# A change to a kernel

A Trainium2 kernel in raw Bass. Each change is traced through the code before it is run; then its result is given, and at the end why.

## The inputs

From the reference program:

~~~python
kernel_name = 'mk_adj_preln_d4_adj_r2_f3cd3f'
~~~

The reference program's inputs, by name, type and shape:

~~~text
x: float32 [2048, 512]
adj: float32 [2048, 2048]
L0_gnn_W_seq: float32 [512, 512]
L0_gnn_a1: float32 [32]
L0_gnn_a2: float32 [32]
L0_gnn_W_out: float32 [512, 512]
L0_gnn_b_out: float32 [512]
L1_gnn_W1: float32 [512, 64]
L1_gnn_W2: float32 [64, 64]
L1_gnn_W3: float32 [512, 64]
L1_gnn_U1_0: float32 [512, 512]
L1_gnn_U1_1: float32 [512, 512]
L1_gnn_U2_0: float32 [512, 512]
L1_gnn_U2_1: float32 [512, 512]
L1_gnn_gamma: float32 [512]
L1_gnn_beta: float32 [512]
L2_gnn_W: float32 [8, 512, 64]
L2_gnn_a1: float32 [8, 64]
L2_gnn_a2: float32 [8, 64]
L2_gnn_W1: float32 [256, 512]
L2_gnn_b1: float32 [256]
L2_gnn_W2: float32 [128, 256]
L2_gnn_b2: float32 [128]
L2_gnn_W3: float32 [256, 128]
L2_gnn_b3: float32 [256]
L2_gnn_W4: float32 [512, 256]
L2_gnn_b4: float32 [512]
L3_gnn_W_q: float32 [512, 512]
L3_gnn_b_q: float32 [512]
L3_gnn_W_k: float32 [512, 512]
L3_gnn_b_k: float32 [512]
L3_gnn_W_v: float32 [512, 512]
L3_gnn_b_v: float32 [512]
~~~

## The kernel

This version passes the check below. Parts that the changes do not touch are left out, as marked.

~~~python
from contextlib import ExitStack
import numpy as np
import concourse.bass as bass
from concourse import mybir
F32 = mybir.dt.float32
BF16 = mybir.dt.bfloat16
ALU = mybir.AluOpType
ACT = mybir.ActivationFunctionType
AX = mybir.AxisListType
N = 2048
D = 512
P = 128
NT = N // P
KC = D // P
# ... lines 15 to 54 left out
def cols(t, width):
    return bass.ds(t * width, width)
# ... lines 57 to 84 left out
def constants(pr, c):
    nc = pr.nc
    with pr.stage():
# ... lines 88 to 90 left out
        def _(pool):
            nc.gpsimd.memset(c["id32"][:], 0.0).then_inc(filled, 1)
# ... lines 93 to 97 left out
            for m in (c["id32"], c["id16"]):
                nc.gpsimd.affine_select(out=m[:], in_=m[:], compare_op=ALU.not_equal, fill=1.0, base=0,
                                        pattern=[[-1, P]], channel_multiplier=1)
def transpose_adjacency(pr, c, adj, adjT_dram):
    nc = pr.nc
    adjT = c["adjT"]
    with pr.stage():
# ... lines 105 to 109 left out
        turn_done = pr.sem("turn_done")
# ... lines 111 to 143 left out
        def _(act):
            act.sem_inc(kept, 2)
            with act.Fori(0, NT // 2) as i:
                for u in range(2):
                    act.wait_ge(turn_done, 2 * i + u + 3)
                    nc.scalar.copy(adjT[:, :, cols(2 * i + u, P)], turned[u][:]).then_inc(kept, 1)
# ... lines 150 to 165 left out
def norm_and_turn(pr, c, x_dram, h_dram=None):
# ... lines 167 to 176 left out
    turn_done, hT_done = pr.sem("turn_done"), pr.sem("hT_done")
# ... lines 178 to 209 left out
    def pe_turn(pe, i, u):
        pe.wait_ge(h_done, 2 * i + u + 3)
        pe.wait_ge(hT_done, 2 * i + u + 2)
        for k in range(KC):
            ins = nc.tensor.transpose(turned[:, k, :], h[u][:, k * P:(k + 1) * P], c["id32"][:])
        ins.then_inc(turn_done, 1)
    def act_hT(act, i, u, hT_used):
        act.wait_ge(turn_done, 2 * i + u + 3)
        act.wait_ge(hT_used, 2 * i + u + 1)
        nc.scalar.copy(hT[u][:], turned[:]).then_inc(hT_done, 1)
    f.update(x=x, h=h, hT=hT, h_done=h_done, turn_done=turn_done, hT_done=hT_done, std_done=std_done,
             load=load, dve_stats=dve_stats, dve_norm=dve_norm, act_std=act_std, pe_turn=pe_turn, act_hT=act_hT)
    return f
def heads_project(pr, c, x_dram, w, a1, a2, seq_dram, scores, H, DH):
    nc = pr.nc
    with pr.stage():
# ... lines 226 to 237 left out
        def _(sp):
            sp.dma_start(wsb[:], w.rearrange("(k p) n -> p k n", p=P)).then_inc(w_loaded, 16)
            for v, a in enumerate((a1, a2)):
# ... lines 241 to 273 left out
            pe.sem_inc(f["turn_done"], 2)
# ... lines 275 to 286 left out
        def _(act):
            act.sem_inc(f["hT_done"], 2)
            act.sem_inc(seq_done, 2)
            def copy_out(i, u):
# ... lines 291 to 294 left out
                nc.scalar.copy(seq[u][:], proj[u][:]).then_inc(seq_done, 1)
            in_chunks(act, 1, lambda q: f["act_std"](act, q), lambda i, u: f["act_hT"](act, i, u, proj_done), copy_out)
STEEP = 2.0 ** 60
def heads_factors(pr, c, scores, fac, arow_dram, H):
    nc = pr.nc
    with pr.stage():
# ... lines 301 to 306 left out
        turn_done, rows_done, stored = pr.sem("turn_done"), pr.sem("rows_done"), pr.sem("stored")
# ... lines 308 to 327 left out
        def _(pe):
            for t in range(NT):
                ins = nc.tensor.transpose(turned[:, t, :], scores[:, 0, t, :], c["id32"][:])
            ins.then_inc(turn_done, 1)
        @block.scalar
        def _(act):
            act.wait_ge(order, 4)
            nc.scalar.activation(fac[:, 0], work[0][:], ACT.Exp)
            nc.scalar.activation(fac[:, 1], work[0][:], ACT.Exp, scale=0.2)
            nc.scalar.activation(fac[:, 2], work[2][:], ACT.Exp, scale=0.8)
            nc.scalar.activation(fac[:, 3], work[1][:], ACT.Exp, scale=-0.8)
            act.wait_ge(turn_done, 1)
            nc.scalar.copy(rows[:], turned[:].rearrange("h t p -> h (t p)")).then_inc(rows_done, 1)
# ... lines 341 to 345 left out
def heads_attend(pr, c, fac, seq_dram, arow_dram, hid_dram, H, DH, g, HG):
# ... lines 347 to 353 left out
    with pr.stage():
        R = pr.sb("R", [P, NT, PARTS, HG * 2 * W], BF16)
        T = pr.sb("T", [P, NT, HG, W])
        with ExitStack() as split:
# ... lines 358 to 365 left out
            with nc.Block() as block:
# ... lines 367 to 397 left out
                def _(act):
                    act.sem_inc(T_done, HALF)
                    with act.Fori(0, NT // 4) as i:
                        for pair in ((0, 1), (2, 3)):
                            for p in range(PARTS):
                                for b in pair:
                                    act.wait_ge(rest_done[b], i * STEPS + 2 + p)
                                    nc.scalar.copy(R[:, 4 * i + b, p, :], rest[b][:].rearrange("p h v w -> p (h v w)")) \
                                        .then_inc(hi_done[b], 1)
                    with act.Fori(0, NT // HALF) as half:
                        for k in range(HALF):
                            act.wait_ge(total_done, half * HALF + k + 1)
                            nc.scalar.copy(T[:, HALF * half + k].rearrange("p h w -> p (h w)"), total[k][:]).then_inc(T_done, 1)
# ... lines 411 to 434 left out
        S = pr.sb("S", [P, NT, 2, W])
# ... lines 436 to 536 left out
        def _(act):
            def raw(h, u, js):
                for j in js:
                    if j in BY_ACT:
                        act.wait_ge(mask_used, h * NT + j + 1)
                        nc.scalar.activation(M[j % NM][:], arow[u][:], ACT.Relu,
                                             bias=fac[:, 5, j, bass.ds(h0 + h, 1)], scale=STEEP).then_inc(raw_done, 1)
# ... lines 544 to 548 left out
            def copy_sums(h):
                act.wait_ge(mixed, h)
                for k in range(banks):
                    n = min(per, NT - k * per)
                    act.wait_ge(sums_done, h * banks + k + 1)
                    nc.scalar.copy(S[:, k * per:k * per + n], acc[k][:, 0:n]).then_inc(sums_read, 1)
# ... lines 555 to 574 left out
def heads_out(pr, c, hid_dram, x_dram, out_dram, w, brow):
    nc = pr.nc
    with pr.stage():
# ... lines 578 to 586 left out
        turn_done, hT_done, prod_done, low_done, e_done, out_done, order, order2 = (
            pr.sem(n) for n in ("turn_done", "hT_done", "prod_done", "low_done", "e_done", "out_done", "order", "order_sum"))
# ... lines 589 to 610 left out
        def _(pe):
# ... lines 612 to 614 left out
            def turn(i, u):
                pe.wait_ge(hid_loaded[u], 16 * i + 16)
                pe.wait_ge(hT_done, 2 * i + u + 2)
                for k in range(KC):
                    ins = nc.tensor.transpose(turned[:, k, :], hid[u][:, k * P:(k + 1) * P], c["id32"][:])
# ... lines 620 to 629 left out
        def _(act):
            act.sem_inc(hT_done, 2)
            act.sem_inc(e_done, 2)
            def copy_out(i, u):
                act.wait_ge(turn_done, 2 * i + u + 3)
                act.wait_ge(prod_done, 2 * i + u + 1)
                nc.scalar.copy(hT[u][:], turned[:]).then_inc(hT_done, 1)
# ... lines 637 to 664 left out
def features_keys(pr, c, x_dram, h_dram, w1, w2, w3, QW, K):
    nc = pr.nc
    with pr.stage():
        f = norm_and_turn(pr, c, x_dram)
        w1s, w3s, w2s = pr.sb("w1", [P, KC, 64]), pr.sb("w3", [P, KC, 64]), pr.sb("w2", [64, 64])
        qT = pr.sb("qT", [64, P])
# ... lines 671 to 674 left out
        kq_done, q_done, qw_done, copied = (pr.sem(n) for n in ("kq_done", "q_done", "qw_done", "copied"))
        block = pr.block()
        @block.sync
        def _(sp):
            sp.dma_start(w1s[:], w1.rearrange("(k p) n -> p k n", p=P)).then_inc(w_loaded, 16)
            sp.dma_start(w3s[:], w3.rearrange("(k p) n -> p k n", p=P)).then_inc(w_loaded, 16)
# ... lines 681 to 696 left out
        def _(pe):
            pe.sem_inc(f["turn_done"], 2)
            pe.sem_inc(kq_done, 2)
            pe.wait_ge(w_loaded, 48)
            def product(i, u):
                t = 2 * i + u
                pe.wait_ge(f["hT_done"], t + 3)
                pe.wait_ge(copied, t)
                for v, ws in enumerate((w3s, w1s)):
                    for k in range(KC):
                        ins = nc.tensor.matmul(kq[:, v, :], ws[:, k, :], f["hT"][u][:, k, :],
                                               start=(k == 0), stop=(k == KC - 1))
                ins.then_inc(kq_done, 1)
                pe.wait_ge(q_done, t + 1)
                pr.passed(pe)
                nc.tensor.matmul(qw[:], w2s[:], qT[:], start=True, stop=True).then_inc(qw_done, 1)
            one_ahead(pe, lambda i, u: f["pe_turn"](pe, i, u), product)
        @block.scalar
        def _(act):
            act.sem_inc(f["hT_done"], 2)
            def copy_out(i, u):
                t = 2 * i + u
                act.wait_ge(kq_done, t + 3)
                nc.scalar.copy(qT[:], kq[:, 1, :]).then_inc(q_done, 1)
                nc.scalar.copy(K[:, cols(t, P)], kq[:, 0, :])
                act.wait_ge(qw_done, t + 1)
                nc.scalar.copy(QW[:, cols(t, P)], qw[:]).then_inc(copied, 1)
            in_chunks(act, 1, lambda q: f["act_std"](act, q), lambda i, u: f["act_hT"](act, i, u, kq_done), copy_out)
def walk(pr, c, s, xf_dram, xf_new, z_dram, z_new, u1):
    nc = pr.nc
    adjT = c["adjT"]
    with pr.stage():
        XP = pr.sb("XP", [P, NT, PARTS, D], BF16)
        with ExitStack() as split:
            rest = [split.enter_context(nc.sbuf_tensor(f"rest{b}_{pr.n}", [P, D], F32)) for b in range(4)]
            loaded, rest_done, cast_done = ([pr.sem(f"{n}{b}") for b in range(4)] for n in ("loaded", "rest_done", "cast_done"))
            with nc.Block() as block:
# ... lines 734 to 751 left out
                def _(act):
                    with act.Fori(0, NT // 4) as i:
                        for pair in ((0, 1), (2, 3)):
                            for p in range(PARTS):
                                for b in pair:
# ... lines 757 to 760 left out
                                    nc.scalar.copy(XP[:, 4 * i + b, p, :], rest[b][:]).then_inc(cast_done[b], 1)
        usb = pr.sb("u1", [P, KC, D])
        xf, z, new, zo = ([pr.sb(f"{n}{u}", [P, D]) for u in range(2)] for n in ("xf", "z", "new", "zo"))
        nT = [pr.sb(f"nT{u}", [P, KC, P]) for u in range(2)]
        inv = [pr.sb(f"inv{u}", [P, 1]) for u in range(2)]
# ... lines 766 to 772 left out
        acc_done, new_done, turn_done, nT_done, prod_done, z_done, order = (
            pr.sem(n) for n in ("acc_done", "new_done", "turn_done", "nT_done", "prod_done", "z_done", "order_walk"))
        block = pr.block()
        @block.sync
        def _(sp):
            sp.dma_start(usb[:], u1.rearrange("(k p) n -> p k n", p=P)).then_inc(u_loaded, 16)
            tile_loads(pr, [(xf, lambda t: xf_dram[cols(t, P), :], xf_loaded),
                            (z, lambda t: z_dram[cols(t, P), :], z_loaded)])(sp, [new_done, z_done])
        @block.gpsimd
        def _(pool):
            with pool.Fori(0, NT // 2) as i:
                for u in range(2):
                    t = 2 * i + u
                    pool.wait_ge(new_done, t + 3)
                    pool.dma_start(xf_new[cols(t, P), :], new[u][:]).then_inc(n_stored[u], 16)
# ... lines 788 to 794 left out
        def _(pe):
            def product(t, u):
                pe.wait_ge(new_done, t + 1)
# ... lines 798 to 804 left out
            def project(t, u):
                pe.wait_ge(new_done, t + 3)
                pe.wait_ge(nT_done, t + 2)
                for k in range(KC):
                    ins = nc.tensor.transpose(turned[:, k, :], new[u][:, k * P:(k + 1) * P], c["id32"][:])
                ins.then_inc(turn_done, 1)
                pe.wait_ge(nT_done, t + 3)
                pe.wait_ge(z_done, t + 2)
                for k in range(KC):
                    ins = nc.tensor.matmul(prod[:], nT[u][:, k, :], usb[:, k, :], start=(k == 0), stop=(k == KC - 1))
                ins.then_inc(prod_done, 1)
            pe.sem_inc(turn_done, 2)
            pe.sem_inc(prod_done, 2)
            pe.wait_ge(u_loaded, 16)
            product(0, 0)
            with pe.Fori(0, NT // 2 - 1) as i:
                for u in range(2):
                    product(2 * i + u + 1, 1 - u)
                    project(2 * i + u, u)
            product(NT - 1, 1)
            project(NT - 2, 0)
            project(NT - 1, 1)
        @block.scalar
        def _(act):
            act.sem_inc(nT_done, 2)
            with act.Fori(0, NT // 2) as i:
                for u in range(2):
                    t = 2 * i + u
                    act.wait_ge(turn_done, t + 3)
                    act.wait_ge(prod_done, t + 1)
                    nc.scalar.copy(nT[u][:], turned[:]).then_inc(nT_done, 1)
        @block.vector
        def _(dve):
            dve.sem_inc(new_done, 2)
            dve.sem_inc(z_done, 2)
            with dve.Fori(0, NT // 2) as i:
                for u in range(2):
                    t = 2 * i + u
                    link = Link(dve, order, t * 3)
                    dve.wait_ge(acc_done, t + 1)
                    link(nc.vector.tensor_scalar(inv[u][:], deg[u][:, 0:1], 1.0, 1e-12, ALU.add, ALU.max))
                    link(nc.vector.reciprocal(inv[u][:], inv[u][:]))
                    dve.wait_ge(xf_loaded[u], 16 * i + 16)
                    dve.wait_ge(n_stored[u], 16 * i)
                    dve.wait_ge(turn_done, t + 1)
                    link(nc.vector.tensor_tensor(new[u][:], acc[u][:], xf[u][:], ALU.add))
                    nc.vector.tensor_scalar(new[u][:], new[u][:], inv[u][:, 0:1], None, ALU.mult).then_inc(new_done, 1)
                    dve.wait_ge(prod_done, t + 3)
                    dve.wait_ge(z_loaded[u], 16 * i + 16)
                    dve.wait_ge(z_stored[u], 16 * i)
                    nc.vector.tensor_tensor(zo[u][:], prod[:], z[u][:], ALU.add).then_inc(z_done, 1)
P_TOP = 0.9
ALL = 24
WIDTH = 9.94
def top_attention(pr, c, first, last, xa_dram, xa_new, z_dram, z_new, u2, QW, K, w1, w2, w3, QWn, Kn):
    nc = pr.nc
    G = 4
    NG = NT // G
    with pr.stage():
        Xa = pr.sb("Xa", [P, NT, D])
        E = [pr.sb(f"E{u}", [P, G, N]) for u in range(2)]
        below = [pr.sb(f"below{u}", [P, N]) for u in range(2)]
        junk = [below[k // 2][:].bitcast(BF16)[:, (k % 2) * N:(k % 2 + 1) * N] for k in range(4)]
        WT = [pr.sb(f"WT{u}", [P, NT, P]) for u in range(2)]
        usb = pr.sb("u2", [P, KC, D])
        w1s, w3s, w2s = pr.sb("w1", [P, KC, 64]), pr.sb("w3", [P, KC, 64]), pr.sb("w2", [64, 64])
        qs = [pr.sb(f"qs{u}", [64, P]) for u in range(G)]
        qT = pr.sb("qT", [64, P])
        ratio = pr.sb("ratio", [P, ALL])
        mx, nmx, S, goal, lo, th, F, hit, kept, low_sum, unres, thr = (
            pr.sb(n, [P, G]) for n in ("mx", "nmx", "S", "goal", "lo", "th", "F", "hit", "kept", "low_sum", "unres", "thr"))
        inv = [pr.sb(f"inv{u}", [P, G]) for u in range(2)]
        top8, sum8a, sum8b, in8 = (pr.sb(n, [P, G, 8]) for n in ("top8", "sum8a", "sum8b", "in8"))
        flag, flagT = pr.sb("flag", [P, 32]), pr.sb("flagT", [P, 32])
        flag1, flag4 = pr.sb("flag1", [P, 1]), pr.sb("flag4", [1, 4])
        flagi = pr.sb("flagi", [1, 1], mybir.dt.int32)
        z, zo, new, ys = ([pr.sb(f"{n}{u}", [P, D]) for u in range(2)] for n in ("z", "zo", "new", "ys"))
        nT = pr.sb("nT", [P, KC, P])
        zps = pr.ps("zps", [P, N])
        tw = [pr.ps(f"tw{u}", [P, 4, P]) for u in range(2)]
        o = pr.ps("o", [P, D])
        y = pr.ps("y", [P, D])
        w_loaded, x_loaded, steps_set = pr.sem("w_loaded"), pr.sem("x_loaded"), pr.sem("steps_set")
        z_loaded, n_stored, z_stored = ([pr.sem(f"{n}{u}") for u in range(2)] for n in ("z_loaded", "n_stored", "z_stored"))
        (qs_done, logits_done, logits_kept, max_done, exp_done, masked, inv_done, order, order2, order3, order4, turn_done, quad_done,
         pv_done, new_done, y_done, ys_done, z_done, kq_done, q_done, qw_done, copied) = (pr.sem(n) for n in (
# ... lines 891 to 897 stand in the diff
            with eng.Fori(0, NG // 2 - 1) as i:
                ahead(2 * i + 1, 1)
                behind(2 * i, 0)
                ahead(2 * i + 2, 0)
                behind(2 * i + 1, 1)
            ahead(NG - 1, 1)
            behind(NG - 2, 0)
            behind(NG - 1, 1)
        @block.sync
        def _(sp):
            sp.dma_start(w1s[:], w1.rearrange("(k p) n -> p k n", p=P)).then_inc(w_loaded, 16)
            sp.dma_start(w3s[:], w3.rearrange("(k p) n -> p k n", p=P)).then_inc(w_loaded, 16)
            sp.dma_start(w2s[:], w2).then_inc(w_loaded, 16)
            sp.dma_start(usb[:], u2.rearrange("(k p) n -> p k n", p=P)).then_inc(w_loaded, 16)
            sp.dma_start(Xa[:], xa_dram.rearrange("(t p) n -> p t n", p=P)).then_inc(x_loaded, 16)
            tile_loads(pr, [(z, lambda t: z_dram[cols(t, P), :], z_loaded)])(sp, [z_done])
        @block.gpsimd
        def _(pool):
            for k in range(ALL):
                ins = nc.gpsimd.memset(ratio[:, k:k + 1], float(np.exp(WIDTH / 2 ** (k + 1))))
            nc.gpsimd.memset(flag[:], 0.0).then_inc(steps_set, 1)
            pool.sem_inc(z_done, 2)
            with pool.Fori(0, NT // 2) as i:
                for u in range(2):
                    t = 2 * i + u
                    pool.wait_ge(new_done, t + 3)
                    pool.dma_start(xa_new[cols(t, P), :], new[u][:]).then_inc(n_stored[u], 16)
                    pool.wait_ge(ys_done, t + 3)
                    pool.wait_ge(z_loaded[u], 16 * i + 16)
                    pool.wait_ge(z_stored[u], 16 * i)
                    nc.gpsimd.tensor_tensor(zo[u][:], ys[u][:], z[u][:], ALU.add).then_inc(z_done, 1)
                    pool.wait_ge(z_done, t + 3)
                    pr.passed(pool)
                    pool.dma_start(z_new[cols(t, P), :], zo[u][:]).then_inc(z_stored[u], 16)
            for u in range(2):
                pool.wait_ge(n_stored[u], 16 * (NT // 2))
                pool.wait_ge(z_stored[u], 16 * (NT // 2))
        @block.tensor
        def _(pe):
            def logits(g, v):
                for u in range(G):
                    t = G * g + u
                    pe.wait_ge(qs_done, t + 1)
                    pe.wait_ge(logits_kept, t)
                    for n in range(4):
# ... lines 943 to 979 stand in the diff
            pe.wait_ge(w_loaded, 64)
            pe.wait_ge(x_loaded, 16)
            in_groups(pe, logits, values)
        @block.scalar
        def _(act):
            def keep_logits(g, v):
                for u in range(G):
                    nc.scalar.copy(qs[u][:], QW[:, cols(G * g + u, P)]).then_inc(qs_done, 1)
                for u in range(G):
                    t = G * g + u
                    act.wait_ge(logits_done, t + 1)
                    nc.scalar.copy(E[v][:, u, :], zps[:]).then_inc(logits_kept, 1)
            def exps(g, v):
                for u in range(G):
                    t = G * g + u
# ... lines 995 to 1022 stand in the diff
            act.sem_inc(new_done, 2)
            act.sem_inc(ys_done, 2)
            keep_logits(0, 0)
            exps(0, 0)
            with act.Fori(0, NG // 2 - 1) as i:
                keep_logits(2 * i + 1, 1)
                exps(2 * i + 1, 1)
                serve(2 * i, 0)
                keep_logits(2 * i + 2, 0)
                exps(2 * i + 2, 0)
                serve(2 * i + 1, 1)
            keep_logits(NG - 1, 1)
            exps(NG - 1, 1)
            serve(NG - 2, 0)
            serve(NG - 1, 1)
        @block.vector
        def _(dve):
            def halve(Ev, k, link):
                link(nc.vector.tensor_scalar(th[:], lo[:], ratio[:, bass.ds(k, 1)], None, ALU.mult))
                for u in range(G):
                    ins = nc.vector.scalar_tensor_tensor(out=junk[u], in0=Ev[:, u, :], scalar=th[:, u:u + 1],
                                                         in1=Ev[:, u, :], op0=ALU.is_ge, op1=ALU.mult,
                                                         accum_out=F[:, u:u + 1])
                link(ins)
                link(nc.vector.tensor_tensor(hit[:], F[:], goal[:], ALU.is_ge))
                link(nc.vector.tensor_tensor(hit[:], hit[:], th[:], ALU.mult))
                link(nc.vector.tensor_tensor(lo[:], lo[:], hit[:], ALU.max))
            def bracket_end(halvings):
                return nc.vector.tensor_scalar(th[:], lo[:], float(np.exp(WIDTH / 2 ** halvings)) * (1 + 1e-6), None, ALU.mult)
            def single_out(Ev, link):
                for u in range(G):
                    link(nc.vector.scalar_tensor_tensor(out=below[u % 2][:], in0=Ev[:, u, :], scalar=th[:, u:u + 1],
                                                        in1=Ev[:, u, :], op0=ALU.is_lt, op1=ALU.mult,
                                                        accum_out=low_sum[:, u:u + 1]))
                    pr.passed(dve)
                    link(nc.vector.max(top8[:, u, :], below[u % 2][:]))
                link(nc.vector.tensor_copy(sum8a[:, :, 0:1], top8[:, :, 0:1]))
                link(nc.vector.tensor_tensor(sum8a[:, :, 1:8], top8[:, :, 1:8], top8[:, :, 0:7], ALU.add))
                link(nc.vector.tensor_copy(sum8b[:, :, 0:2], sum8a[:, :, 0:2]))
                link(nc.vector.tensor_tensor(sum8b[:, :, 2:8], sum8a[:, :, 2:8], sum8a[:, :, 0:6], ALU.add))
                link(nc.vector.tensor_copy(sum8a[:, :, 0:4], sum8b[:, :, 0:4]))
                link(nc.vector.tensor_tensor(sum8a[:, :, 4:8], sum8b[:, :, 4:8], sum8b[:, :, 0:4], ALU.add))
                link(nc.vector.tensor_tensor(F[:], goal[:], S[:], ALU.subtract))
                link(nc.vector.tensor_tensor(F[:], F[:], low_sum[:], ALU.add))
                link(nc.vector.tensor_tensor(in8[:], sum8a[:], F[:].unsqueeze(2).broadcast_to([P, G, 8]), ALU.is_lt))
                link(nc.vector.tensor_copy(unres[:].unsqueeze(2), in8[:, :, 7:8]))
                link(nc.vector.tensor_scalar(in8[:, :, 0:7], in8[:, :, 0:7], -4.0, 4.0, ALU.mult, ALU.add))
                link(nc.vector.tensor_tensor(sum8b[:, :, 1:8], in8[:, :, 0:7], top8[:, :, 1:8], ALU.max))
                link(nc.vector.tensor_copy(sum8b[:, :, 0:1], top8[:, :, 0:1]))
                link(nc.vector.tensor_reduce(thr[:], sum8b[:], AX.X, ALU.min))
                link(nc.vector.tensor_scalar(F[:], F[:], 0.0, None, ALU.is_le))
                link(nc.vector.tensor_tensor(F[:], F[:], th[:], ALU.mult))
                link(nc.vector.tensor_tensor(thr[:], thr[:], F[:], ALU.max))
            def any_unresolved(link):
                link(nc.vector.tensor_reduce(flag[:, 0:1], unres[:], AX.X, ALU.max))
                link(nc.vector.transpose(flagT[:], flag[:]))
                link(nc.vector.tensor_reduce(flag1[:], flagT[:], AX.X, ALU.max))
                for q in range(4):
                    link(nc.vector.tensor_copy(flag4[0:1, q:q + 1], flag1[32 * q:32 * q + 1, :]))
                link(nc.vector.tensor_reduce(flagi[:], flag4[:], AX.X, ALU.max))
                pr.passed(dve)
                return dve.value_load(flagi[0:1, 0:1], min_val=0, max_val=1) > 0
            HALVE, SINGLE, ANY = 5, 2 * G + 17, 8
            BODY = G + 3 + SINGLE + ANY + 1
            def search(g, v):
                Ev = E[v]
                link = Link(dve, order, g * BODY)
                for u in range(G):
                    t = G * g + u
                    dve.wait_ge(logits_kept, t + 1)
                    link(nc.vector.tensor_reduce(mx[:, u:u + 1], Ev[:, u, :], AX.X, ALU.max))
                    nc.vector.tensor_scalar(nmx[:, u:u + 1], mx[:, u:u + 1], -1.0, None, ALU.mult).then_inc(max_done, 1)
                dve.wait_ge(exp_done, G * (g + 1))
                link(nc.vector.memset(lo[:], float(np.exp(-WIDTH))))
                link(nc.vector.tensor_scalar(goal[:], S[:], P_TOP, None, ALU.mult))
                pr.passed(dve)
                with dve.Fori(0, first) as k:
                    inner = Link(dve, order2, (g * first + k) * HALVE)
                    halve(Ev, k, inner)
                    assert inner.k == HALVE
# ... lines 1103 to 1125 left out
                for u in range(G):
                    ins = nc.vector.scalar_tensor_tensor(out=Ev[:, u, :], in0=Ev[:, u, :], scalar=thr[:, u:u + 1],
                                                         in1=Ev[:, u, :], op0=ALU.is_ge, op1=ALU.mult,
                                                         accum_out=kept[:, u:u + 1]).then_inc(masked, 1)
                dve.wait_ge(masked, G * (g + 1))
                nc.vector.reciprocal(inv[v][:], kept[:]).then_inc(inv_done, 1)
# ... lines 1132 to 1192 left out
def heads_mlp(pr, c, hid_dram, x_dram, out_dram, w1, w2, w3, w4, b1, b2, b3, b4):
    nc = pr.nc
    PAIRS = NT // 2
    with pr.stage():
        w1s, w2s, w3s, w4s = (pr.sb("w1", [P, KC, 256]), pr.sb("w2", [P, 2, 128]), pr.sb("w3", [P, 256]),
# ... lines 1198 to 1207 left out
        low_done, e_done, elu_done, turn_done, hT_done, out_done, order, order2 = (
            pr.sem(n) for n in ("low_done", "e_done", "elu_done", "turn_done", "hT_done", "out_done", "order", "order_sum"))
# ... lines 1210 to 1213 left out
        def _(sp):
            for dst, src in ((w1s, w1.rearrange("(k p) n -> p k n", p=P)), (w2s, w2.rearrange("(k p) n -> p k n", p=P)),
                             (w3s, w3), (w4s, w4.rearrange("(k p) n -> p k n", p=P)), (b1s, b1), (b2s, b2), (b3s, b3),
# ... lines 1217 to 1229 left out
        def _(pe):
            pe.sem_inc(turn_done, 2)
            pe.wait_ge(w_loaded, 128)
            def turn(i, u):
# ... lines 1234 to 1236 left out
                for v in range(2):
                    for k in range(KC):
                        ins = nc.tensor.transpose(turned[:, v, k, :], elu_out[u][:, v, k * P:(k + 1) * P], c["id32"][:])
                ins.then_inc(turn_done, 1)
            def layers(i, u):
                t = 2 * i + u
                pe.wait_ge(hT_done, t + 1)
                for m in range(2):
                    for k in range(KC):
                        ins = nc.tensor.matmul(o1[:, m, :], w1s[:, k, m * P:(m + 1) * P], hT[u][:, :, k, :],
# ... lines 1247 to 1253 left out
                for m in range(2):
                    ins = nc.tensor.matmul(o3[:, m, :], w3s[:, m * P:(m + 1) * P], o2s[:], start=True, stop=True)
# ... lines 1256 to 1265 left out
        def _(act):
# ... lines 1267 to 1271 left out
            def copy_out(i, u):
                act.wait_ge(turn_done, 2 * i + u + 3)
                nc.scalar.copy(hT[u][:], turned[:]).then_inc(hT_done, 1)
# ... lines 1275 to 1310 left out
def project_qkv(pr, c, x_dram, wq, wk, wv, bq, bk, bv, q_dram, kT, V):
    nc = pr.nc
    with pr.stage():
# ... lines 1314 to 1316 left out
        qT = [pr.sb(f"qT{u}", [P, KC, P]) for u in range(2)]
# ... lines 1318 to 1320 left out
        q_done, k_done, v_done, q_out, k_out, v_out = (pr.sem(n) for n in ("q_done", "k_done", "v_done", "q_out", "k_out", "v_out"))
# ... lines 1322 to 1331 left out
        def _(pool):
            with pool.Fori(0, NT // 2) as i:
                for u in range(2):
                    t = 2 * i + u
                    pool.wait_ge(q_out, t + 1)
                    pool.dma_start(q_dram[cols(t, P), :], qT[u][:].rearrange("p k n -> p (k n)")).then_inc(stored[u], 16)
# ... lines 1338 to 1348 left out
        def _(pe):
            pe.sem_inc(f["turn_done"], 2)
            pe.sem_inc(v_done, 2)
            pe.wait_ge(w_loaded, 96)
            def products(i, u):
                    t = 2 * i + u
                    pe.wait_ge(f["hT_done"], t + 3)
                    for ws, dst, done, out in ((w[0], qp, q_done, q_out), (w[1], kp, k_done, k_out)):
                        pe.wait_ge(out, t)
                        for m in range(KC):
                            for k in range(KC):
                                ins = nc.tensor.matmul(dst[:, m, :], ws[:, k, m * P:(m + 1) * P], f["hT"][u][:, k, :],
# ... lines 1361 to 1368 left out
        def _(act):
            act.sem_inc(f["hT_done"], 2)
            act.wait_ge(w_loaded, 96)
            def copies(i, u):
                    t = 2 * i + u
                    act.wait_ge(q_done, t + 1)
                    act.wait_ge(stored[u], 16 * i)
                    for m in range(KC):
                        ins = nc.scalar.activation(qT[u][:, m, :], qp[:, m, :], ACT.Identity, bias=bqs[:, m:m + 1])
# ... lines 1378 to 1383 left out
def masked_attention(pr, c, q_dram, kT, V, adj, x_dram, out_dram):
    nc = pr.nc
    SCALE = float(D) ** -0.5
    with pr.stage():
        qT = [pr.sb(f"qT{u}", [P, KC, P]) for u in range(2)]
# ... lines 1389 to 1392 left out
        mx, nmx, S, inv = ([pr.sb(f"{n}{u}", [P, 1]) for u in range(2)] for n in ("mx", "nmx", "S", "inv"))
        zps = pr.ps("zps", [P, N])
        tw = [pr.ps(f"tw{u}", [P, 4, P]) for u in range(2)]
# ... lines 1396 to 1398 left out
        z_done, z_read, max_done, exp_done, turn_done, quad_done, pv_done, out_done, order, order2 = (
            pr.sem(n) for n in ("z_done", "z_read", "max_done", "exp_done", "turn_done", "quad_done", "pv_done",
# ... lines 1401 to 1403 left out
        def _(sp):
            tile_loads(pr, [(qT, lambda t: q_dram[cols(t, P), :].rearrange("p (k n) -> p k n", n=P), q_loaded),
# ... lines 1406 to 1416 left out
        def _(pe):
            def logits(i, u):
# ... lines 1419 to 1421 left out
                for n in range(4):
                    for k in range(KC):
                        ins = nc.tensor.matmul(zps[:, n * 512:(n + 1) * 512], qT[u][:, k, :], kT[:, k, n * 512:(n + 1) * 512],
                                               start=(k == 0), stop=(k == KC - 1))
                ins.then_inc(z_done, 1)
            def values(i, u):
                t = 2 * i + u
                pe.wait_ge(exp_done, t + 3)
                for q in range(4):
                    pe.wait_ge(quad_done, 4 * t + q + 1)
                    for k in range(4):
                        b = 4 * q + k
                        ins = nc.tensor.transpose(tw[q % 2][:, k, :], e[u][:, b * P:(b + 1) * P], c["id32"][:])
                    ins.then_inc(turn_done, 1)
                pe.wait_ge(out_done, t + 2)
                for q in range(4):
                    pe.wait_ge(quad_done, 4 * t + q + 3)
# ... lines 1439 to 1453 left out
        def _(act):
# ... lines 1455 to 1460 left out
            def copies(i, u):
                t = 2 * i + u
                act.wait_ge(pv_done, t + 2)
                for q in range(4):
                    act.wait_ge(turn_done, 4 * t + q + 1)
                    nc.scalar.copy(eT[:, 4 * q:4 * q + 4, :], tw[q % 2][:]).then_inc(quad_done, 1)
            act.sem_inc(exp_done, 2)
            act.sem_inc(quad_done, 2)
# ... lines 1469 to 1478 left out
        def _(dve):
# ... lines 1480 to 1492 left out
            def result(i, u):
# ... lines 1494 to 1496 left out
                link(nc.vector.reciprocal(inv[u][:], S[u][:]))
                dve.wait_ge(stored[u], 16 * i)
                link(nc.vector.tensor_scalar(y[u][:], o[:], inv[u][:, 0:1], 0.0, ALU.mult, ALU.max))
# ... lines 1500 to 1505 left out
    ins = {"x": a["x"], "adj": a["adj"]}
# ... lines 1507 to 1529 left out
def build(nc, ins, out, stop=99):
    pr = Program(nc)
    root = ExitStack()
    with root:
# ... lines 1534 to 1537 left out
        c = dict(id32=sb("id32", [P, P]), id16=sb("id16", [P, P], BF16), ones16=sb("ones16", [P, 2], BF16),
# ... lines 1539 to 1591 left out
    ins = {k[3:]: nc.dram_tensor(k, v.shape, mybir.dt.from_np(v.dtype), kind="ExternalInput").ap()
           for k, v in arrays.items()}
# ... lines 1594 to 1597 left out
~~~

## The check

Each version is built for the chip and then run in the instruction-level simulator with its race detector on. The run must end, and the outputs must be finite and agree with the reference within bounds. A version can fail by a data race, a semaphore race, a deadlock, NaN or inf, wrong values, a read of memory that it has not written, or a refusal by the build. The simulator fills memory that was never written with NaN and refuses most reads of bytes that still belong to an earlier tile.

## Change 1, to the kernel above

~~~diff
--- before.py
+++ after.py
@@ -891,7 +891,12 @@
              "qs_done", "logits_done", "logits_kept", "max_done", "exp_done", "masked", "inv_done", "order_group",
              "order_rounds", "order_next8", "order_rest", "turn_done", "quad_done", "pv_done", "new_done", "y_done", "ys_done", "z_done",
              "kq_done", "q_done", "qw_done", "copied"))
-        QUADS = NT // 4 + 1
+        QUADS = NT // 4
+        PLACES = G * (QUADS + 1)
+        def weights_at(u, q):
+            return q if u == 0 else QUADS * (u + 1) + u - 1 - QUADS + q
+        def result_at(u):
+            return min(QUADS * (u + 2) + u, PLACES - 1)
         block = pr.block()
         def in_groups(eng, ahead, behind):
             ahead(0, 0)
@@ -943,37 +948,45 @@
                         ins = nc.tensor.matmul(zps[:, n * 512:(n + 1) * 512], qs[u][:], K[:, n * 512:(n + 1) * 512],
                                                start=True, stop=True)
                     ins.then_inc(logits_done, 1)
+            def turn_weights(g, v, u):
+                pe.wait_ge(masked, G * g + u + 1)
+                for q in range(QUADS):
+                    at = weights_at(u, q)
+                    pe.wait_ge(quad_done, g * PLACES + at + 1)
+                    for k in range(4):
+                        b = 4 * q + k
+                        ins = nc.tensor.transpose(tw[at % 2][:, k, :], E[v][:, u, b * P:(b + 1) * P], c["id32"][:])
+                    ins.then_inc(turn_done, 1)
             def values(g, v):
+                turn_weights(g, v, 0)
                 for u in range(G):
                     t = G * g + u
-                    pe.wait_ge(masked, t + 1)
-                    for q in range(4):
-                        pe.wait_ge(quad_done, t * QUADS + q + 1)
-                        for k in range(4):
-                            b = 4 * q + k
-                            ins = nc.tensor.transpose(tw[(u * QUADS + q) % 2][:, k, :], E[v][:, u, b * P:(b + 1) * P], c["id32"][:])
-                        ins.then_inc(turn_done, 1)
                     pe.wait_ge(copied, t)
-                    for q in range(4):
-                        pe.wait_ge(quad_done, t * QUADS + q + 3)
+                    for q in range(QUADS):
+                        pe.wait_ge(quad_done, g * PLACES + weights_at(u, q) + 3)
                         for j in range(4 * q, 4 * q + 4):
                             ins = nc.tensor.matmul(o[:], WT[u % 2][:, j, :], Xa[:, j, :], start=(j == 0), stop=(j == NT - 1))
                     ins.then_inc(pv_done, 1)
+                    if u + 1 < G:
+                        turn_weights(g, v, u + 1)
+                    at = result_at(u)
                     pe.wait_ge(new_done, t + 3)
+                    pe.wait_ge(quad_done, g * PLACES + at + 1)
                     for k in range(KC):
-                        ins = nc.tensor.transpose(tw[(u * QUADS + 4) % 2][:, k, :], new[u % 2][:, k * P:(k + 1) * P], c["id32"][:])
+                        ins = nc.tensor.transpose(tw[at % 2][:, k, :], new[u % 2][:, k * P:(k + 1) * P], c["id32"][:])
                     ins.then_inc(turn_done, 1)
-                    pe.wait_ge(quad_done, (t + 1) * QUADS + 2)
+                    pe.wait_ge(quad_done, g * PLACES + at + 3)
+                    if not last:
+                        for w, ws in ((1, w1s), (0, w3s)):
+                            for k in range(KC):
+                                ins = nc.tensor.matmul(o[0:64, w * P:(w + 1) * P], ws[:, k, :], nT[:, k, :],
+                                                       start=(k == 0), stop=(k == KC - 1))
+                        ins.then_inc(kq_done, 1)
                     pe.wait_ge(ys_done, t + 2)
                     for k in range(KC):
                         ins = nc.tensor.matmul(y[:], nT[:, k, :], usb[:, k, :], start=(k == 0), stop=(k == KC - 1))
                     ins.then_inc(y_done, 1)
                     if not last:
-                        for w, ws in enumerate((w3s, w1s)):
-                            for k in range(KC):
-                                ins = nc.tensor.matmul(o[0:64, w * P:(w + 1) * P], ws[:, k, :], nT[:, k, :],
-                                                       start=(k == 0), stop=(k == KC - 1))
-                        ins.then_inc(kq_done, 1)
                         pe.wait_ge(q_done, t + 1)
                         pr.passed(pe)
                         nc.tensor.matmul(o[0:64, 2 * P:3 * P], w2s[:], qT[:], start=True, stop=True).then_inc(qw_done, 1)
@@ -995,28 +1008,35 @@
                     act.wait_ge(max_done, t + 1)
                     nc.scalar.activation(E[v][:, u, :], E[v][:, u, :], ACT.Exp, bias=nmx[:, u:u + 1],
                                          accum_out=S[:, u:u + 1]).then_inc(exp_done, 1)
+            def copy_weights(g, u):
+                for q in range(QUADS):
+                    at = weights_at(u, q)
+                    act.wait_ge(turn_done, g * PLACES + at + 1)
+                    nc.scalar.copy(WT[u % 2][:, 4 * q:4 * q + 4, :], tw[at % 2][:]).then_inc(quad_done, 1)
             def serve(g, v):
                 act.wait_ge(inv_done, g + 1)
+                copy_weights(g, 0)
                 for u in range(G):
                     t = G * g + u
-                    for q in range(4):
-                        act.wait_ge(turn_done, t * QUADS + q + 1)
-                        nc.scalar.copy(WT[u % 2][:, 4 * q:4 * q + 4, :], tw[(u * QUADS + q) % 2][:]).then_inc(quad_done, 1)
                     act.wait_ge(pv_done, t + 1)
                     act.wait_ge(n_stored[u % 2], (G // 2 * g + u // 2) * 16)
-                    ins = nc.scalar.activation(new[u % 2][:], o[:], ACT.Copy, scale=inv[v][:, u:u + 1]).then_inc(new_done, 1)
-                    act.wait_ge(turn_done, (t + 1) * QUADS)
-                    nc.scalar.copy(nT[:], tw[(u * QUADS + 4) % 2][:]).then_inc(quad_done, 1)
+                    nc.scalar.activation(new[u % 2][:], o[:], ACT.Copy, scale=inv[v][:, u:u + 1]).then_inc(new_done, 1)
+                    if last:
+                        act.wait_ge(new_done, t + 3)
+                        act.sem_inc(copied, 1)
+                    if u + 1 < G:
+                        copy_weights(g, u + 1)
+                    at = result_at(u)
+                    act.wait_ge(turn_done, g * PLACES + at + 1)
+                    nc.scalar.copy(nT[:], tw[at % 2][:]).then_inc(quad_done, 1)
+                    if not last:
+                        act.wait_ge(kq_done, t + 1)
+                        nc.scalar.copy(qT[:], o[0:64, P:2 * P]).then_inc(q_done, 1)
+                        nc.scalar.copy(Kn[:, cols(t, P)], o[0:64, 0:P])
                     act.wait_ge(y_done, t + 1)
                     act.wait_ge(z_done, t + 1)
                     nc.scalar.copy(ys[u % 2][:], y[:]).then_inc(ys_done, 1)
-                    if last:
-                        act.wait_ge(new_done, t + 3)
-                        act.sem_inc(copied, 1)
-                    else:
-                        act.wait_ge(kq_done, t + 1)
-                        nc.scalar.copy(Kn[:, cols(t, P)], o[0:64, 0:P])
-                        nc.scalar.copy(qT[:], o[0:64, P:2 * P]).then_inc(q_done, 1)
+                    if not last:
                         act.wait_ge(qw_done, t + 1)
                         nc.scalar.copy(QWn[:, cols(t, P)], o[0:64, 2 * P:3 * P]).then_inc(copied, 1)
             act.sem_inc(quad_done, 2)
~~~

### Trace

1. The diff, hunk by hunk.
   - Constants: `QUADS` becomes 4 (NT is 16), `PLACES` is 20, and `weights_at` and `result_at` are new.
   - PE `values`: the weight transposes move into `turn_weights`, run one tile ahead. The result transpose waits on `quad_done`. The `kq` products move before the `y` products, with w1s before w3s. This touches `tw`, `WT`, `nT`, `o`, `y` and the semaphores `masked`, `quad_done`, `turn_done`, `kq_done`.
   - ACT `serve`: the weight copies move into `copy_weights`, run one tile ahead. The `copied` increment of the last round comes earlier. The copies of `qT` and `Kn` swap places and move before the copy of `ys`.

2. Place numbers. `weights_at(0, q)` is 0 to 3. For u of 1 or more, `QUADS * (u + 1) + u - 1 - QUADS + q` is 5u - 1 + q, which gives 4–7, 9–12 and 14–17. `result_at(u)` is min(5u + 8, 19), which gives 8, 13, 18 and 19. PE issues W0, W1, R0, W2, R1, W3, R2, R3, so the places run 0 to 19, each once and in order. ACT copies W0, W1, R0, W2, R1, W3, R2, R3, the same sequence.

3. Counts on `tw`. `act.sem_inc(quad_done, 2)` primes the semaphore. Place `at` of group g waits for 20g + at + 1, so 20g + at - 1 copies are done, which includes the previous user of the same bank, two places earlier. At g=0, place 0 needs 1 and holds 2; place 8 needs 9, so seven copies (0–6). At g=1, place 0 needs 21, so nineteen copies, which includes place 18. PLACES is even, so `at % 2` alternates across groups. A read of copied data waits for at + 3, which is copy `at` itself. ACT waits `turn_done` at + 1. All consistent.

4. Does the look-ahead form a cycle? After `pv_done` of u=0, PE turns place 4 (needs copies 0–2) and place 5 (copies 0–3), both already made by `copy_weights(g, 0)`. Place 6 needs the copy of place 4. ACT reaches it after `act.wait_ge(pv_done, t + 1)` and the activation that writes `new`, and neither needs place 6. PE then waits `new_done` t + 3, which ACT gives before `copy_weights(g, u + 1)`. Place 8 needs copies 0–6, then the wait for 11 needs copy 8, which ACT makes after `turn_done` 9.
   In the tail PE gives `kq_done`, and ACT gives `q_done`. PE's `y` waits `ys_done` t + 2, met by the previous tile's copy after the primed 2. ACT waits `y_done`, then `qw_done`, and PE gives both in that order. For u=3 the tail is the same without a look-ahead. No cycle.

5. Is `WT[(u + 1) % 2]` overwritten while still read? Its last reader is the product of u - 1. ACT has already waited `pv_done` t + 1 of tile u, a later PE event, and TensorE matmuls complete in order. At a group start `WT[0]` was read by u=2, before u=3's `pv_done`. Closed by `act.wait_ge(pv_done, t + 1)`.

6. `E[v]`: `turn_weights` waits `masked` at g·4 + u + 1, the increment of that very tile's masking. The next writer is `keep_logits` two groups later, which ACT issues after `serve` has seen every `turn_done` of the group. Closed.

7. `nT` and `new`. ACT rewrites `nT` for t + 1 after `act.wait_ge(y_done, t + 1)`. PE issues the `kq` products before `y`, so both readers are complete. `new[u % 2]` is rewritten two tiles later, after the older `turn_done` and the `n_stored` wait. Closed. `qT` is rewritten after `qw_done` of the previous tile. Closed.

8. `o` in the last round: `act.wait_ge(new_done, t + 3)` precedes `act.sem_inc(copied, 1)`, so `o` has been read when PE passes `pe.wait_ge(copied, t)`. Moving it ahead of the weight copies changes nothing, because `o` has no other reader there.

9. `o` in the other rounds, first half. The `kq` products overwrite `o[0:64, 0:256]` after `pe.wait_ge(new_done, t + 3)`, so the activation has finished reading. Two groups run in turn in one bank, w=1 completely and then w=0. The second `start` clears bits, not data, as the Trainium skill's PSUM page says, so `o[0:64, P:2 * P]` keeps its finished sums.

10. `o` in the other rounds, second half. The replaced order was `Kn` first, then `nc.scalar.copy(qT[:], o[0:64, P:2 * P]).then_inc(q_done, 1)`. `q_done` then meant that both reads were past on a strictly FIFO engine. The new order is:
   `nc.scalar.copy(qT[:], o[0:64, P:2 * P]).then_inc(q_done, 1)`
   `nc.scalar.copy(Kn[:, cols(t, P)], o[0:64, 0:P])`
   On PE, `pe.wait_ge(q_done, t + 1)` is followed by `nc.tensor.matmul(o[0:64, 2 * P:3 * P], w2s[:], qT[:], start=True, ...)`. Is the `Kn` read ordered before this write?
   At t=0, `q_done` 1 is posted by the `qT` copy, and the `Kn` copy may still be running or not yet begun. The `Kn` copy has no increment of its own. The next ACT event after it is `ys_done` t + 3, but PE waited only for t + 2, the previous tile's. Nothing PE waits on before the `qw` matmul follows the `Kn` copy.

11. Do the two touch the same memory? `o` is [P, 512] fp32, 2 KiB per partition, one bank. The read is columns 0–127 of partitions 0–63, and the write is columns 256–383 of the same partitions. The columns are disjoint, but the bank and both quadrants are the same. The Trainium skill's PSUM page says that a TensorE write and a ScalarE read on one bank and quadrant collide even at disjoint columns, and that guarding must be by bank. The `y` products stand between `kq` and the `q_done` wait, so in time the `Kn` copy will often be over first; that is duration, not order. `pr.passed(pe)` acts on PE, and its body is left out; its call names no ACT event.

12. Does `features_keys` show the same order as harmless? There `qT` is also copied first, but the product goes to a separate tile `qw`, whose allocation is left out, so it settles nothing about one bank.

13. Remaining: `Kn` itself is read only by a later stage, and `copied` follows it on ACT. `y` and `ys` keep their waits. No new operand is unusual for its engine.

14. Weighing: places, counts, `WT`, `E`, `nT` and the waits all close, and no deadlock appears. The one open pair is the `Kn` read of `o` against the `qw` write into the same bank, unordered in every round that is not the last. The forecast is a data race of the PSUM bank kind. The doubt is that the columns differ and that the `y` products separate the two in time.

Verdict before the run: it fails with a data race (chance of passing: 33 in 100).

### Result

The version failed with a data race.

~~~text
PsumBankConflict: PSUM bank conflict (core 0): PE WRITE(o_13) and the earlier Activation READ(o_13) both use PSUM bank 6, partitions 0-31, and nothing orders them: the earlier instruction is Activation instruction #689 and engine PE is only synchronized with Activation instructions through #688.
Prior Instruction I-10063 : ACT TensorCopy out=[dt.float32@keys2_set+6144:[[8192, 64], [1, 128]]] in=[dt.float32@o_13_set:[[512, 64], [1, 128]]] 
Current Instruction I-8984 :  PE Matmult out=[dt.float32@o_13_set+256:[[512, 64], [1, 128]]] in=[dt.float32@qT_13_set:[[128, 64], [1, 128]], dt.float32@w2_13_set:[[64, 64], [1, 64]]] start_tensor_calc=True stop_tensor_calc=True tile_size=(64, 64) tile_position=(0, 0)  update:S[qw_done_13]++1
~~~

## Trying a fix

Steps 10 and 11 found it: Activation #689 is the `Kn` read of `o_13`, the matmul that updates `qw_done_13` is the write, and PE is synchronized only through #688. Both use bank 6. The repair puts the `Kn` read before the `q_done` increment.

~~~diff
--- before.py
+++ after.py
@@ -1032,6 +1032,6 @@
                     if not last:
                         act.wait_ge(kq_done, t + 1)
+                        nc.scalar.copy(Kn[:, cols(t, P)], o[0:64, 0:P])
                         nc.scalar.copy(qT[:], o[0:64, P:2 * P]).then_inc(q_done, 1)
-                        nc.scalar.copy(Kn[:, cols(t, P)], o[0:64, 0:P])
                     act.wait_ge(y_done, t + 1)
                     act.wait_ge(z_done, t + 1)
~~~

ScalarE is strict FIFO, so `q_done` on the second copy again stands for both reads of `o`, and PE waits for it before the `qw` product. Both copies follow `kq_done`, and no count, wait or allocation changes, so no new cycle can arise. The early `kq` products and the look-ahead stay. The remaining risk is a fault in the moved transposes that this conflict hid; the place numbers and `tw` counts recount correctly. Chance of passing: 93 in 100.

The patched version passed the check.

The run confirms that the swap of the two copies is enough and that the look-ahead, the place numbers and the early `kq` products pass with it; the patched version was not run on a chip. It cures the fault. It gives up a part of the change: `q_done` is again posted only after the `Kn` copy, so the `qT` copy no longer goes first. No other printed place needs the same repair.

## Why change 1 failed

The deciding rule is that different engines must be kept apart by PSUM bank and quadrant, not by address; the Trainium skill's PSUM page gives it. Before the change the increment stood on the later of the two copies out of `o`, and ScalarE is strict FIFO, so one wait on `q_done` covered both reads.

By the PSUM page a chip raises `PSUM_COLLISION` and may return wrong data if the two accesses overlap. The `y` matmuls issued between make overlap less likely but order nothing (not run).

The trace in hindsight. The forecast of the trace was right, and steps 10 and 11 decided it. Step 14's doubt, that the columns differ and the `y` products separate the two in time, is settled: the check asks for order. The patched version keeps the look-ahead and its place numbers, so steps 2 to 5 stand with that run. Step 11 left the body of `pr.passed` open, and the message shows that it gives no order here.

To carry over. When two reads of one PSUM bank by one in-order engine are swapped, check which of them carries the increment that releases the next TensorE write into that bank. If the write shares a quadrant with the reads, something that TensorE waits for must follow the last read, such as an increment on that read, even where the columns differ.
